# A change to a kernel

A Trainium2 kernel in raw Bass. Each change is traced through the code before it is run; then its result is given, and at the end why.

## The inputs

From the reference program:

~~~python
kernel_name = 'mk_hybrid_d2_jaxref_r4_c755e7'
~~~

The reference program's inputs, by name, type and shape:

~~~text
L0_attn_a_x: float32 [4, 1024, 256]
L0_attn_a_ln_g: float32 [256]
L0_attn_a_ln_b: float32 [256]
L0_attn_a_W_in: float32 [256, 1024]
L0_attn_a_conv_w: float32 [512, 1, 4]
L0_attn_a_conv_b: float32 [512]
L0_attn_a_W_xproj: float32 [512, 48]
L0_attn_a_W_dt: float32 [16, 512]
L0_attn_a_b_dt: float32 [512]
L0_attn_a_A_log: float32 [512, 16]
L0_attn_a_D: float32 [512]
L0_attn_a_W_out: float32 [512, 256]
L0_attn_b_w: float32 [256]
L0_attn_b_u: float32 [256]
L0_attn_b_rk: float32 [256]
L0_attn_b_rv: float32 [256]
L0_attn_b_rr: float32 [256]
L0_attn_b_crk: float32 [256]
L0_attn_b_crr: float32 [256]
L0_attn_b_Wk: float32 [256, 256]
L0_attn_b_Wv: float32 [256, 256]
L0_attn_b_Wr: float32 [256, 256]
L0_attn_b_Wck: float32 [1024, 256]
L0_attn_b_Wcv: float32 [256, 1024]
L0_attn_b_Wcr: float32 [256, 256]
L0_attn_b_ln1_g: float32 [256]
L0_attn_b_ln1_b: float32 [256]
L0_attn_b_ln2_g: float32 [256]
L0_attn_b_ln2_b: float32 [256]
L0_ffn_W_router: float32 [8, 256]
L0_ffn_b_router: float32 [8]
L0_ffn_experts_inter: float32 [8, 256, 1024]
L0_ffn_experts_out: float32 [8, 1024, 256]
L1_attn_a_A_log: float32 [256, 16]
L1_attn_a_D_param: float32 [256]
L1_attn_a_W_delta: float32 [256, 256]
L1_attn_a_b_delta: float32 [256]
L1_attn_a_W_B: float32 [256, 16]
L1_attn_a_W_C: float32 [256, 16]
L1_attn_a_W_router: float32 [256, 4]
L1_attn_a_Wg: float32 [4, 256, 512]
L1_attn_a_Wu: float32 [4, 256, 512]
L1_attn_a_Wd: float32 [4, 512, 256]
L1_attn_a_wn_exp: float32 [4, 512]
L1_attn_a_norm_w: float32 [256]
L1_attn_b_wq: float32 [256, 64]
L1_attn_b_bq: float32 [64]
L1_attn_b_wqc: float32 [64, 128]
L1_attn_b_bqc: float32 [128]
L1_attn_b_wqr: float32 [256, 128]
L1_attn_b_bqr: float32 [128]
L1_attn_b_wkv: float32 [256, 64]
L1_attn_b_bkv: float32 [64]
L1_attn_b_wkr: float32 [256, 128]
L1_attn_b_bkr: float32 [128]
L1_attn_b_wkc: float32 [64, 128]
L1_attn_b_bkc: float32 [128]
L1_attn_b_wv: float32 [64, 256]
L1_attn_b_bv: float32 [256]
L1_attn_b_wo: float32 [256, 256]
L1_attn_b_bo: float32 [256]
L1_ffn_Wr: float32 [256, 16]
L1_ffn_Wg: float32 [16, 256, 128]
L1_ffn_Wu: float32 [16, 256, 128]
L1_ffn_Wd: float32 [16, 128, 256]
L1_ffn_Sg: float32 [256, 256]
L1_ffn_Su: float32 [256, 256]
L1_ffn_Sd: float32 [256, 256]
~~~

## The kernel

This version passes the check below. Parts that the changes do not touch are left out, as marked.

~~~python
import itertools
from contextlib import ExitStack
import numpy as np
import concourse.bass as bass
from concourse import mybir
F32, BF16, I32 = mybir.dt.float32, mybir.dt.bfloat16, mybir.dt.int32
ACT, ALU, AX = mybir.ActivationFunctionType, mybir.AluOpType, mybir.AxisListType
P = 128
NB, L, D = 4, 1024, 256
T_ALL = NB * L
NT = T_ALL // P
DT = D // P
CH = 512
NC = T_ALL // CH
TPC = CH // P
CPB = L // CH
# ... lines 17 to 20 left out
        self.sem, self.base, self.step, self.n = sem, base, step, 0
    def up(self):
        self.n += 1
        return self.sem, self.step
# ... lines 25 to 27 left out
    def at(self, i):
        return self.sem, self.base + (i + 1) * self.step if i >= 0 else 0
# ... lines 30 to 33 left out
class Queue:
    def __init__(self, e):
        self.e, self.seen = e, {}
    def wait_ge(self, sem, value):
        if self.seen.get(sem.name, 0) < value:
            self.e.wait_ge(sem, value)
            self.seen[sem.name] = value
class Core:
    def __init__(self, nc, stack, W, x_in):
        self.nc, self.stack, self.W, self.x_in = nc, stack, W, x_in
        self.V, self.S, self.G, self.T, self.Q = (
            Queue(e) for e in (nc.vector, nc.scalar, nc.gpsimd, nc.tensor, nc.sync))
        self.idle = {"engine": [], "dma": [], "gather": []}
        self.used, self.stage, self.n_sems = [], 0, 0
        self.meet = stack.enter_context(nc.semaphore("stage_end"))
        self.met, self.owed, self.kept = 0, None, None
    def event(self, step=1, of="engine"):
# ... lines 51 to 58 left out
    def events(self, n, step=1, of="engine"):
        return [self.event(step, of) for _ in range(n)]
# ... lines 61 to 81 left out
    def barrier(self):
        self.meet_all()
        for s, of in self.used:
            self.idle[of].append((s.sem, max(s.base, s.total())))
        self.used = []
class Memory:
    def __init__(self, K):
        self.K, self.stack = K, ExitStack()
# ... lines 90 to 106 left out
    for _ in range(n):
        next(side, None)
class LayerNorm:
    def __init__(self, K, M, n, sets=1, tag=""):
        self.K, self.n, self.sets = K, n, sets
# ... lines 112 to 115 left out
        self.step, self.varied, self.rooted, self.applied = K.events(4)
    def vector_stats(self, i, src):
        V, s = self.K.V, i % self.sets
# ... lines 119 to 129 left out
        G, s = self.K.G, i % self.sets
# ... lines 131 to 134 left out
        V, s = self.K.V, i % self.sets
# ... lines 136 to 140 left out
class RowNorm:
    def __init__(self, K, M, again=False, residual=False, tag=""):
        self.K, self.again, self.residual = K, again, residual
# ... lines 144 to 151 left out
        self.step, self.taken, self.g_step, self.made, self.used = K.events(5)
    def vector_stats(self, i, src, tick):
        V = self.K.V
# ... lines 155 to 159 left out
        for t in range(TPC):
            done = V.e.bn_aggr(self.mv[:, t, :], self.st[:, t, :])
        done.then_inc(*self.taken.up())
    def gpsimd_factors(self, i):
        G, eps = self.K.G, LN_EPS
        var, mean = self.mv[:, :, 1], self.mv[:, :, 0]
        G.wait_ge(*self.taken.at(i))
        G.wait_ge(*self.used.at(i - 1))
        G.e.tensor_scalar(self.minus[:], mean, -1.0, None, ALU.mult)
        made = G.e.tensor_scalar(self.ve[:, 0, :], var, eps, None, ALU.add)
# ... lines 170 to 191 left out
class Scan:
    RING, AHEAD = 6, 3
    def __init__(self, K, M, passes, ns, shares, prologue, behind=0):
        self.K, self.M, self.passes, self.ns, self.shares = K, M, passes, ns, shares
# ... lines 196 to 204 left out
        self.decayed, self.fed, self.step, self.scanned, self.carried, self.carried_g = K.events(6)
# ... lines 206 to 213 left out
        return self.carried.at(sum(self.has_next(i) for i in range(g)))
    def carried_g_at(self, g):
        return self.carried_g.at(sum(self.has_next(i) and self.share(i) < 2 for i in range(g)))
    def program(self, begin, unit, end, early=nothing, front=nothing, late=nothing, back=nothing):
        whole = 1 << 30
        Side(early(0)).until(whole)
        first, second = Side(front(0)), Side(early(1))
# ... lines 221 to 256 left out
        V, ns = self.K.V, self.ns
# ... lines 258 to 287 left out
        S, ns = self.K.S, self.ns
# ... lines 289 to 318 left out
        G, ns = self.K.G, self.ns
# ... lines 320 to 348 left out
        T, ns, ident = self.K.T, self.ns, self.K.ident
# ... lines 350 to 373 left out
def mamba_stage(K, W):
    V, S, G, T, Q = K.V, K.S, K.G, K.T, K.Q
    X = K.X
# ... lines 377 to 398 left out
    bank = M.ps("front", [P, 2, CH])
    vec_here, w_in_here, w_here, a_exp, a_ready = *K.events(3, 16, "dma"), *K.events(2)
    step, step_g, normed, turned, h_made, in_made, tap_begun, tapped, hist_made = K.events(9)
    z_copied, late_made, late_added, u_made, z_made, bc_made, rows_made, dtp_made = K.events(8)
    abs_made, soft_exp, log_made, dt_made, dtu_made, out_made, out_added = K.events(7)
# ... lines 404 to 417 left out
    def vector():
# ... lines 419 to 422 left out
        def front(c):
# ... lines 424 to 454 left out
        def back(c):
            yield 13
            x4 = X[:, chunk_tiles(c), :].rearrange("p (a t) e -> p a (t e)", a=2)
            V.wait_ge(*out_made.at(c))
            V.wait_ge(*ln.used.at(c))
            V.e.tensor_tensor(x4, x4, bank[:], ALU.add).then_inc(*out_added.up())
# ... lines 461 to 464 left out
    def scalar():
# ... lines 466 to 471 left out
        def early(c):
# ... lines 473 to 484 left out
            made.then_inc(*ln.used.up())
        def front(c):
# ... lines 487 to 507 left out
            S.wait_ge(*out_made.at(c - 2))
# ... lines 509 to 532 left out
    def gpsimd():
# ... lines 534 to 539 left out
        def front(c):
# ... lines 541 to 568 left out
    def tensor():
# ... lines 570 to 573 left out
        def front(c):
# ... lines 575 to 613 left out
        def back(c):
# ... lines 615 to 622 left out
            made.then_inc(*out_made.up())
            free[:] = [out_added.at(c)] * 2
        T.wait_ge(*a_exp.at(1))
        sc.tensor(skip, u, u_made, front=front, late=late, back=back)
# ... lines 627 to 638 left out
class Routing:
    def __init__(self, K, M, E, logits, within=None, totals=None, normalise=False):
        self.K, self.E, self.normalise = K, E, normalise
# ... lines 642 to 652 left out
        self.step, self.centred, self.raised, self.masked, self.ranked, self.routed = K.events(6)
    def scalar_exp(self):
        S = self.K.S
# ... lines 656 to 658 left out
        T = self.K.T
# ... lines 660 to 664 left out
    def vector_route(self, made):
        K, E = self.K, self.E
        weight, slots = [w[:] for w in K.pick_weight], self.slots
        V, e = K.V, K.V.e
        p, a, b, red, oh = self.p, self.a, self.b, self.red, self.oh
        def then(inst):
            inst.then_inc(*self.step.up())
            V.wait_ge(*self.step.now())
        V.wait_ge(*made)
        then(e.tensor_reduce(red[:], self.logits[:], AX.X, ALU.max))
        e.tensor_tensor(p[:], self.logits[:], last(red[:], E), ALU.subtract).then_inc(*self.centred.up())
        V.wait_ge(*self.raised.at(0))
        then(e.tensor_reduce(red[:], p[:], AX.X, ALU.add))
        then(e.reciprocal(red[:], red[:]))
        then(e.tensor_tensor(p[:], p[:], last(red[:], E), ALU.mult))
        then(e.tensor_scalar(self.rev[:], K.iota[:, 0:E], -1.0, float(E), ALU.mult, ALU.add))
        for i, of in ((0, p), (1, a)):
            then(e.tensor_reduce(weight[i], of[:], AX.X, ALU.max))
            then(e.tensor_tensor(b[:], of[:], last(weight[i], E), ALU.is_equal))
            then(e.tensor_tensor(b[:], b[:], mid(self.rev[:], NT), ALU.mult))
            then(e.tensor_reduce(red[:], b[:], AX.X, ALU.max))
            then(e.tensor_tensor(oh[i][:], b[:], last(red[:], E), ALU.is_equal))
            if i == 0:
                then(e.scalar_tensor_tensor(a[:], oh[0][:], -2.0, p[:], ALU.mult, ALU.add))
        e.tensor_tensor(self.mask[:], oh[0][:], oh[1][:], ALU.add).then_inc(*self.masked.up())
        then(e.memset(self.keep[:], 1.0))
        then(e.memset(self.keep[:, :, 0], 0.0))
        V.wait_ge(*self.ranked.at(0))
        then(e.tensor_copy(self.tot[:], self.totals[:].rearrange("p t e -> p e t")))
        flat = lambda t: t[:].rearrange("p e t -> p (e t)")
        then(e.tensor_tensor_scan(flat(self.cum), flat(self.keep), flat(self.tot), 0.0, ALU.mult, ALU.add))
        then(e.tensor_scalar(self.keep[:], mid(K.iota[:, 0:NT], E), float(P), None, ALU.mult))
        then(e.tensor_tensor(self.small[:], last(self.cum[:, :, NT - 1], NT), self.keep[:], ALU.is_gt))
        then(e.tensor_reduce(self.nt[:], self.small[:], AX.X, ALU.add))
        then(e.memset(self.ones[:], 1.0))
        then(e.tensor_tensor_scan(self.end[:], self.ones[:], self.nt[:], 0.0, ALU.mult, ALU.add))
        then(e.tensor_tensor(self.nt[:], self.end[:], self.nt[:], ALU.subtract))
        then(e.tensor_scalar(self.nt[:], self.nt[:], float(P), None, ALU.mult))
        then(e.tensor_tensor(self.cum[:], self.cum[:], self.tot[:], ALU.subtract))
        then(e.tensor_tensor(a[:], self.within[:], self.cum[:].rearrange("p e t -> p t e"), ALU.add))
        then(e.tensor_tensor(a[:], a[:], mid(self.nt[:], NT), ALU.add))
        for i in range(2):
            then(e.tensor_tensor(b[:], a[:], oh[i][:], ALU.mult))
            then(e.tensor_reduce(slots[:, i, :], b[:], AX.X, ALU.add))
        e.engine_nop().then_inc(*self.routed.up())
    def vector_tiles(self):
        K, E = self.K, self.E
        V, e = K.V, K.V.e
# ... lines 713 to 733 left out
    def __init__(self, K, M, slots, bank, n, work, planes=False):
        self.K, self.slots, self.n, self.planes = K, slots, n, planes
        self.table = bank[:, 0:2 * n].rearrange("p (a n) -> p a n", a=2)
# ... lines 737 to 741 left out
        at, tiles = self.RING * lanes, self.GROUP * 2 * n
# ... lines 743 to 747 left out
        self.rows_at, self.at = M.sb("rows_at", [P, n], I32), M.sb("row_of_place", [P, n])
        self.empty, self.results_at = M.sb("empty_place", [P, n]), M.sb("results_at", [P, n], I32)
        self.here, self.step, self.compared, self.by_lane, self.by_tile, self.summed, self.made = K.event(16, "dma"), *K.events(6)
# ... lines 751 to 756 left out
        V, e = self.K.V, self.K.V.e
# ... lines 758 to 769 left out
        K, V, e = self.K, self.K.V, self.K.V.e
# ... lines 771 to 779 left out
        S = self.K.S
# ... lines 781 to 787 left out
        G = self.K.G
# ... lines 789 to 796 left out
        T, r = self.K.T, g % self.RING
# ... lines 798 to 805 left out
        V = self.K.V
# ... lines 807 to 823 left out
        self.K, self.to = K, to
# ... lines 825 to 833 left out
class Combine:
    def __init__(self, K, M, into, ring, step):
        self.K, self.into, self.ring, self.per = K, into, ring, step
        self.got = [[M.sb(f"gathered{i}_{j}", [P, D]) for j in range(2)] for i in range(ring)]
        self.arrived, self.step, self.added, self.next = K.events(ring, 32, "gather"), K.event(), K.event(), 0
    def gpsimd_gather(self, n):
        G, K = self.K.G, self.K
        for t in range(self.next, min(self.next + n, NT)):
            s = t % self.ring
            G.wait_ge(*self.added.at((t - self.ring) // self.per if t >= self.ring else -1))
# ... lines 844 to 852 left out
    def vector_group(self, k):
        V, K = self.K.V, self.K
        tiles = range(k * self.per, (k + 1) * self.per)
        for i in range(2):
# ... lines 857 to 861 left out
            made.then_inc(*(self.added if i else self.step).up())
            V.wait_ge(*(self.added if i else self.step).now())
# ... lines 864 to 867 left out
        self.K = K
# ... lines 869 to 876 left out
        S, K = self.K.S, self.K
# ... lines 878 to 884 left out
        T = self.K.T
# ... lines 886 to 892 left out
class NormedCombine:
    def __init__(self, K, M, rows, norm_w, room):
        self.K, self.rows, self.norm_w = K, rows, norm_w
# ... lines 896 to 900 left out
        self.step, self.added, self.squared, self.varied, self.rooted, self.scaled, self.done = K.events(7)
    def sync_chunk(self, c):
        self.K.Q.wait_ge(*self.added.at(c - 2))
        self.planes.sync(c)
    def vector_add(self, c):
        V, K = self.K.V, self.K
# ... lines 907 to 914 left out
    def scalar_square(self, c):
        S = self.K.S
        S.wait_ge(*self.added.at(c))
# ... lines 918 to 922 left out
        G, tiles = self.K.G, chunk_tiles(c)
# ... lines 924 to 926 left out
    def vector_chunk(self, c):
        K, V, tiles = self.K, self.K.V, chunk_tiles(c)
# ... lines 929 to 941 left out
        made.then_inc(*self.done.up())
        V.wait_ge(*self.done.at(c))
class Ranks:
    def __init__(self, K, M, E, parts, cap, rows, where, capped, slots=None, place_rows=None):
        self.K, self.E, self.cap, self.rows, self.where, self.capped, self.slots = K, E, cap, rows, where, capped, slots
        self.place_rows = place_rows
        self.part_of, self.first = {}, []
# ... lines 949 to 960 left out
        self.before, self.nt, self.rev = (M.sb(s, [P, E]) for s in ("count_before", "first_row", "reversed_iota"))
        self.step, self.p_made, self.centred, self.raised, self.masked, self.ranked, self.rank_read, self.routed = K.events(8)
        self.scattered = K.events(self.ring, 2 * TPC * 16, "gather")
    def part(self, c):
        i = self.part_of[c]
        if c + 1 < NC and self.part_of[c + 1] == i:
            return None
        return i, self.sizes[i] * TPC, slice(self.first[i] * TPC, (c + 1) * TPC)
# ... lines 969 to 975 left out
        V = self.K.V
# ... lines 977 to 984 left out
    def vector_route(self, c, bank, normalise=False):
        K, V, E, then = self.K, self.K.V, self.E, self.then
# ... lines 987 to 1087 left out
    def scalar_route(self, c, bank):
        S = self.K.S
        i, n, _ = self.part(c)
# ... lines 1091 to 1094 left out
    def gpsimd_route(self, c, bank):
        G, K = self.K.G, self.K
        i, _, tiles = self.part(c)
        for t in range(tiles.start, tiles.stop):
            yield 7
            G.wait_ge(*self.routed.at(i))
            r = t // TPC % self.ring
            for j in range(2):
                G.e.indirect_dma_start(
                    K.sorted_in,
                    bass.IndirectOffsetOnAxis(ap=self.where[j][:, t:t + 1], axis=0),
                    self.rows[r][:, t % TPC, :], None, bounds_check=CAPPED_SLOTS - 1, oob_is_err=False).then_inc(
                    *self.scattered[r].dma())
    def tensor_route(self, c, take):
        T, K, E = self.K.T, self.K, self.E
        i, n, _ = self.part(c)
        yield 6
        T.wait_ge(*self.masked.at(i))
        f = take(3, self.rank_read.at(i))
        for j, ones in enumerate((K.before, K.ones_bf)):
            made = T.e.matmul(f[:, j * n * E:(j + 1) * n * E], ones[:], self.mask[:, 0:n, :].rearrange("p t e -> p (t e)"),
                              start=True, stop=True)
        made.then_inc(*self.ranked.up())
class CappedFront:
    def __init__(self, K, M, W, parts, ring, table_bank=None):
        self.K, self.W = K, W
        self.E, self.cap = 8, -(-T_ALL * 5 // (4 * 8))
        self.ring = ring
        row = D + 2 if table_bank is None else D
        self.xn = [M.sb(f"routed_xn{i}", [P, TPC, row]) for i in range(ring)]
        self.table, slots = None, None
        self.place_rows = M.sb("place_rows", [P, 2 * NT]) if table_bank is None else None
        if table_bank is not None:
# ... lines 1128 to 1134 stand in the diff
        self.normed = self.ln.used
        self.wr, self.rb = M.sb("w_router", [P, DT, self.E]), M.sb("b_router", [P, self.E])
        self.xT = None
        self.here, self.turned, self.xT_made, self.logit_made = K.event(16, "dma"), *K.events(3)
    def sync(self):
# ... lines 1140 to 1142 left out
        if self.table is None:
            Q.e.dma_start(self.place_rows[:], W["const_slot_rows"][:, 0:2 * NT]).then_inc(*self.here.dma())
    def vector(self, c, bank):
        K, V, E, x4 = self.K, self.K.V, self.E, self.K.X[:, chunk_tiles(c), :]
        yield 0
        for _ in self.ln.vector_stats(c, x4, 0):
# ... lines 1149 to 1152 left out
        V.e.tensor_tensor(self.ranks.probs(c), bank(2)[:, 0:TPC * E].rearrange("p (t e) -> p t e", e=E),
                          mid(self.rb[:], TPC), ALU.add).then_inc(*self.ranks.p_made.up())
    def scalar(self, c, bank):
        S, K = self.K.S, self.K
# ... lines 1157 to 1167 left out
        made.then_inc(*self.ln.used.up())
# ... lines 1169 to 1176 left out
    def tensor(self, c, take):
        T, K, E, xn = self.K.T, self.K, self.E, self.xn[c % self.ring]
        for k in range(DT):
            yield 3
            T.wait_ge(*self.normed.at(c))
            f = take(k, self.xT_made.at(DT * c + k))
# ... lines 1183 to 1188 left out
        f = take(2, self.ranks.p_made.at(c))
        for i in range(TPC):
            for k in range(DT):
                made = T.e.matmul(f[:, i * E:(i + 1) * E], self.xT(c)[:, k, i * P:(i + 1) * P], self.wr[:, k, :],
                                  start=k == 0, stop=k == DT - 1)
        made.then_inc(*self.logit_made.up())
    def of(self, engine):
        r = self.ranks
# ... lines 1197 to 1204 stand in the diff
        return [(9 + g - first, g) for g in range(first, end)]
    def vector_place(self, c, bank):
        yield from self.ranks.vector_route(c, bank)
        self.table.vector_split(self.part(c)[2])
        for i, g in self.groups(c):
            yield i
            self.table.vector_group(g)
    def scalar_place(self, c, bank):
        yield from self.ranks.scalar_route(c, bank)
# ... lines 1214 to 1225 left out
class Turns:
    def __init__(self, K, banks):
        self.K, self.banks, self.n = K, banks, {}
        self.free = [None] * len(banks)
    def next(self, engine):
        self.n[engine] = self.n.get(engine, -1) + 1
        return self.n[engine] % len(self.banks)
def front_steps(front, c, engine, turns, routing_only=False):
    mine = {}
    T = front.K.T
    def look(k):
        return turns.banks[mine[k]][:]
    def take(k, until):
        f = mine[k]
        if turns.free[f] is not None:
            T.wait_ge(*turns.free[f])
        turns.free[f] = until
        return turns.banks[f][:]
    chunk, route = front.of(engine)
    bank = take if engine == "T" else look
    sides = [] if routing_only else [Side(chunk(c, bank))]
# ... lines 1247 to 1253 stand in the diff
        yield
def at_ticks(work, ticks):
    done = {}
    for step in work:
        begin, pace = ticks[step]
        yield begin + pace * done.get(step, 0)
        done[step] = done.get(step, 0) + 1
def merged(*works):
    sides = [Side(w) for w in works]
    while any(s.due is not None for s in sides):
        tick = min(s.due for s in sides if s.due is not None)
# ... lines 1265 to 1282 left out
def moe0_stage(K, W):
    M0 = Memory(K)
    front = CappedFront(K, M0, W, (4, 2, 2), NC, M0.ps("table", [P, CH])[:])
    front.sync()
    front.ranks.vector_constants()
    K.owed_front = front, M0, [(c, False) for c in range(NC)]
    moe0_experts(K, W)
def moe0_experts(K, W):
    V, S, G, T, Q = K.V, K.S, K.G, K.T, K.Q
    front, M0, chunks = K.owed_front
    E, I, CAP = front.E, 1024, front.cap
# ... lines 1294 to 1299 left out
    table = front.table
# ... lines 1301 to 1307 left out
    front.xT = lambda c: front_xT
# ... lines 1309 to 1311 left out
    turns = Turns(K, tbank + hb)
    expert_here, stored = K.events(2, 32, "dma"), K.events(4, 16, "gather")
    step, result_rows = K.events(2)
# ... lines 1315 to 1332 left out
    def sync():
        load_expert(0)
        load_expert(1)
        if table is not None:
            table.sync()
            for c in range(NC):
                Q.wait_ge(*front.normed.at(c))
                Q.e.dma_start(K.token_rows.rearrange("(t p) c -> p t c", p=P)[:, chunk_tiles(c), :], front.xn[c][:]).then_inc(
# ... lines 1341 to 1459 left out
    K.owed, K.owed_front = "planes", None
# ... lines 1461 to 1473 left out
class ChannelLane:
    def __init__(self, K, M, i):
        tile = lambda n, shape: M.sb(f"c{i}_{n}", shape)
        self.hh, self.xb = tile("hh", [P, TPC, D]), tile("xb", [P, DT, 1 + CH])
        self.m0, self.mr = (tile(n, [P, DT, CH]) for n in ("m0", "mr"))
        self.scr = self.hh
def rwkv_stage(K, W):
    V, S, G, T, Q = K.V, K.S, K.G, K.T, K.Q
    X = K.X
    HID = 4 * D
    KH = HID // P
    NEG = -1e38
    WD, U, G1, B1, G2, B2 = 0, 1, 7, 8, 9, 10
    SKEW = 12
    M0 = Memory(K)
    moe = CappedFront(K, M0, W, (2, 2, 2, 1, 1), 3)
    M = Memory(K)
    ln, ln2 = RowNorm(K, M, again=True), RowNorm(K, M, tag="2")
    names = ("k", "v", "r", "cr")
    w = {n: M.sb("w_" + n, [P, DT, D]) for n in names}
    w_ck = M.sb("w_ck", [P, DT, HID])
    w_cv = M.sb("w_cv", [P, KH, D])
    vec = M.sb("rwkv_vectors", [P, DT, 12])
    omr = M.sb("one_minus_mix", [P, DT, 12])
    nu = M.sb("minus_u", [P, DT])
    lanes = [MixLane(K, M, i) for i in range(2)]
    channels = [ChannelLane(K, M, i) for i in range(2)]
    kc = M.sb("kc", [P, KH, CH])
    carry = {n: [M.sb(f"carry_{n}{i}", [P, DT, 1]) for i in range(2)] for n in ("xa", "mx", "rr", "pp", "aa", "xb")}
    banks = [M.ps(f"bank{i}", [P, CH]) for i in range(8)]
    turns, products, outputs = Turns(K, banks[0:2]), Turns(K, banks[2:6]), Turns(K, banks[6:8])
# ... lines 1505 to 1511 stand in the diff
    def bank(of, until):
        f = of.next("T")
        if of.free[f] is not None:
            T.wait_ge(*of.free[f])
        of.free[f] = until
        return of.banks[f]
    def look(of, engine):
        return of.banks[of.next(engine)]
    def behind(c, engine):
        if c + 1 < NC:
            yield from front_steps(moe, c, engine, turns)
    def sync():
# ... lines 1524 to 1532 left out
        Q.e.dma_start(w_cv[:], W["rwkv_Wcv_T"].rearrange("(k p) d -> p k d", p=P)).then_inc(*loaded.dma())
# ... lines 1534 to 1536 left out
    def vector():
# ... lines 1538 to 1554 left out
        def chunk(c):
            b, d2, first = lanes[c % 2], channels[c % 2], c % CPB == 0
            x4 = X[:, chunk_tiles(c), :]
            V.wait_ge(*planes.here(c))
            for i in range(2):
                for t in range(TPC):
                    xt = x4[:, t, :]
# ... lines 1562 to 1646 left out
            for i in range(0, TPC, 2):
                f = look(turns, "V")
                V.wait_ge(*turned_y.at(2 * c + i // 2))
                V.e.tensor_tensor(b.xn[:, i:i + 2, :], b.xn[:, i:i + 2, :],
                                  f[:].rearrange("p (a c) -> p a c", a=2), ALU.add).then_inc(*x1_made.up())
            V.wait_ge(*x1_made.at(2 * c + 1))
            for _ in ln2.vector_stats(c, b.xn, 0):
                pass
            x_grown = own(V.e.tensor_tensor(x4, x4, b.xn[:], ALU.add))
            yield
            yield
            yield "free"
            V.wait_ge(*added.at(4 * (c - 2) + 3))
            column("xb", d2.xb, c, 0.0, xb_begun)
            for k in range(DT):
                look(turns, "V")
            yield
            V.wait_ge(*xb_made.at(2 * c + 1))
            save("xb", d2.xb[:, :, CH:], c)
            yield
            for i, (m, to) in enumerate(((5, d2.m0), (6, d2.mr))):
                V.wait_ge(*begun_b.at(2 * c + i))
                for k in range(DT):
                    made = V.e.scalar_tensor_tensor(to[:, k, :], d2.xb[:, k, 1:], vec[:, k, m:m + 1], to[:, k, :],
                                                    ALU.mult, ALU.add)
                made.then_inc(*mixed_b.up())
            yield
            for h in range(KH + 2):
                if h < KH:
                    look(products, "V")
                yield
            outs = []
            for i in range(TPC + 2):
# ... lines 1680 to 1685 stand in the diff
                    V.e.tensor_tensor(x4[:, i - 2, :], x4[:, i - 2, :], scr, ALU.add).then_inc(*added.up())
                if i < TPC:
                    outs.append(look(outputs, "V"))
                yield
            V.wait_ge(*added.at(4 * c + 3))
            yield from behind(c, "V")
        rounds(chunk, NC, SKEW, 2)
    def scalar():
        S.wait_ge(*vec_here.now())
        S.wait_ge(*prepared.at(0))
        def chunk(c):
            b, d2 = lanes[c % 2], channels[c % 2]
            yield
# ... lines 1699 to 1701 left out
            S.wait_ge(*ln2.used.at(c - 2))
# ... lines 1703 to 1706 left out
            made.then_inc(*ln.used.up())
# ... lines 1708 to 1748 left out
            for d in range(DT):
                S.e.activation(b.eb[:, d, :], b.d1[:, d, :], ACT.Sigmoid, bias=nu[:, d:d + 1])
                S.e.activation(b.rr[:, d, :], b.d1[:, d, :], ACT.Sigmoid, bias=vec[:, d, U:U + 1], scale=-1.0)
            S.wait_ge(*taken.at(6 * c + 5))
            S.e.activation(b.sr[:], b.sr[:], ACT.Sigmoid).then_inc(*gates_made.up())
            yield
            yield
            yield
            for i in range(0, TPC, 2):
                look(turns, "S")
            yield
            yield
            S.wait_ge(*ln2.made.at(c))
            S.wait_ge(*added.at(4 * (c - 2) + 3))
            for t in range(TPC):
                made = S.e.activation(d2.hh[:, t, :], b.xn[:, t, :], ACT.Identity,
                                      bias=ln2.addend[:, 0, t:t + 1], scale=ln2.factor[:, 0, t:t + 1])
            made.then_inc(*ln2.used.up())
            yield "free"
            for k in range(DT):
                f = look(turns, "S")
                S.wait_ge(*turned_b.at(2 * c + k))
                S.e.activation(d2.xb[:, k, 1:], f[:], ACT.Identity,
                               bias=vec[:, k, B2:B2 + 1], scale=vec[:, k, G2:G2 + 1]).then_inc(*xb_made.up())
            yield
            S.wait_ge(*xb_begun.at(c))
            S.wait_ge(*xb_made.at(2 * c + 1))
            for m, to in ((5, d2.m0), (6, d2.mr)):
                S.wait_ge(*moe.logit_made.at(c - 2))
                for k in range(DT):
                    made = S.e.activation(to[:, k, :], d2.xb[:, k, 0:CH], ACT.Copy, scale=omr[:, k, m:m + 1])
                made.then_inc(*begun_b.up())
            yield
            yield
            used = []
            for h in range(KH + 2):
                if 1 <= h <= KH:
                    S.wait_ge(*ck_made.at(KH * c + h - 1))
                    S.wait_ge(*out_made.at(TPC * c - 1))
                    S.e.activation(kc[:, h - 1, :], used[h - 1][:], ACT.Relu).then_inc(*relu_made.up())
                if h >= 2:
                    S.wait_ge(*relu_made.at(KH * c + h - 2))
                    S.e.activation(kc[:, h - 2, :], kc[:, h - 2, :], ACT.Square).then_inc(*sq_made.up())
                if h < KH:
                    used.append(look(products, "S"))
                yield
# ... lines 1795 to 1801 stand in the diff
                if i < TPC:
                    used.append(look(outputs, "S"))
                yield
            yield from behind(c, "S")
        rounds(chunk, NC, SKEW, 2)
    def gpsimd():
        def chunk(c):
            b = lanes[c % 2]
            ln.gpsimd_factors(c)
            for _ in range(15):
# ... lines 1812 to 1831 left out
    def tensor():
        T.wait_ge(*loaded.now())
        def chunk(c):
            b, d2 = lanes[c % 2], channels[c % 2]
# ... lines 1836 to 1843 left out
            T.wait_ge(*ln.used.at(c))
# ... lines 1845 to 1869 left out
            T.wait_ge(*ln2.used.at(c))
            to_channels(d2.hh, turned_b, xb_made)
            for _ in range(3):
                yield
            for h in range(KH + 2):
                if h < KH:
                    T.wait_ge(*mixed_b.at(2 * c))
                    f = bank(products, relu_made.at(KH * c + h))
                    for k in range(DT):
                        made = T.e.matmul(f[:], w_ck[:, k, h * P:(h + 1) * P], d2.m0[:, k, :],
                                          start=k == 0, stop=k == DT - 1)
                    made.then_inc(*ck_made.up())
                yield
            for i in range(TPC + 2):
                if i < TPC:
                    T.wait_ge(*mixed_b.at(2 * c + 1))
# ... lines 1886 to 1893 stand in the diff
                    made.then_inc(*out_made.up())
                yield
            yield from behind(c, "T")
        rounds(chunk, NC, SKEW, 2)
    sync()
    gpsimd()
    vector()
    scalar()
    tensor()
    K.meet_all()
    K.owed, K.owed_front = None, (moe, M0, [(NC - 1, False)])
    M.free()
class ExpertTiles:
    RING = 4
    def __init__(self, K, M, tile_expert, known, E, F, w_gu, w_d, banks, rms=False, results_at=None):
        self.K, self.tile_expert, self.known, self.E, self.F, self.rms, self.n = K, tile_expert, known, E, F, rms, 2 * NT + E
# ... lines 1910 to 1926 left out
        Q, K, RING = self.K.Q, self.K, self.RING
# ... lines 1928 to 1931 left out
        G, s = self.K.G, j % self.RING
# ... lines 1933 to 1936 left out
        K, T, F, FK, RING = self.K, self.K.T, self.F, self.F // P, self.RING
# ... lines 1938 to 1974 left out
        S, F, RING = self.K.S, self.F, self.RING
# ... lines 1976 to 2003 left out
        V, F, FK = self.K.V, self.F, self.F // P
# ... lines 2005 to 2024 left out
        G, K, s = self.K.G, self.K, j % self.RING
        G.wait_ge(*self.copied.at(j))
        G.e.indirect_dma_start(K.planes, bass.IndirectOffsetOnAxis(ap=self.results_at[:, j:j + 1], axis=0),
                               self.out[s][:], None, bounds_check=2 * T_ALL - 1, oob_is_err=False).then_inc(
            *self.stored[s].dma())
    def gpsimd(self, gather):
        G = self.K.G
# ... lines 2032 to 2045 left out
def ssm1_stage(K, W):
    V, S, G, T, Q = K.V, K.S, K.G, K.T, K.Q
    X, E, F, NS = K.X, 4, 512, 16
# ... lines 2049 to 2075 left out
    step, step_g, summed_up, added, turned, x_made, bc_made, rows_made, delta_made, abs_made, soft_exp, log_made = K.events(12)
# ... lines 2077 to 2096 left out
    def vector():
# ... lines 2098 to 2106 left out
        def early(c):
            x4 = X[:, chunk_tiles(c), :]
# ... lines 2109 to 2111 left out
            V.e.tensor_tensor(halves, halves, bank[:], ALU.add).then_inc(*added.up())
            yield 11
            V.wait_ge(*added.at(c))
            yield from ln.vector_stats(c, x4, 11)
        def front(c):
# ... lines 2117 to 2167 left out
    def scalar():
# ... lines 2169 to 2174 left out
        def early(c):
# ... lines 2176 to 2184 left out
            made.then_inc(*ln.used.up())
        def front(c):
# ... lines 2187 to 2229 left out
    def gpsimd():
# ... lines 2231 to 2237 left out
        def front(c):
# ... lines 2239 to 2257 left out
    def tensor():
# ... lines 2259 to 2267 left out
        def front(c):
            r = c % 2
            yield 11
            T.wait_ge(*ln.used.at(c))
# ... lines 2272 to 2331 left out
    banks = (M.ps("transposed", [P, CH]), [M.ps(f"gate_up{i}", [P, 2 * CH]) for i in range(2)],
# ... lines 2333 to 2382 left out
def moe1_stage(K, W):
    V, S, G, T, Q = K.V, K.S, K.G, K.T, K.Q
    X, E, F, FS = K.X, 16, 128, 256
# ... lines 2386 to 2403 left out
    MS = Memory(K)
# ... lines 2405 to 2410 left out
    banks = [MS.ps(f"shared{i}", [P, CH]) for i in range(4)]
    shared_here, experts_here, turned, xT_made, logit_made = K.event(64, "dma"), K.event(16, "dma"), K.event(), K.event(), K.event()
    gate_sum, up_sum, gated, up_copied, mid_g, mid_v, out_sum, out_copied, added_g, added_v = K.events(10)
# ... lines 2414 to 2418 left out
    def sync():
# ... lines 2420 to 2428 left out
        for c in range(NC):
# ... lines 2430 to 2435 left out
            Q.wait_ge(*ln.used.at(c))
# ... lines 2437 to 2439 left out
    def vector():
# ... lines 2441 to 2450 left out
        for c in range(NC):
# ... lines 2452 to 2465 left out
            for i in range(0, TPC, 2):
                b = next(pick)
                if c >= BESIDE:
                    xt = X[:, TPC * c + i:TPC * c + i + 2, :]
                    V.wait_ge(*out_sum.at(2 * c + i // 2))
                    V.e.tensor_tensor(xt, xt, b[:].rearrange("p (a c) -> p a c", a=2), ALU.add).then_inc(*added_v.up())
    def scalar():
        def normalise(c):
# ... lines 2474 to 2477 left out
            made.then_inc(*ln.used.up())
# ... lines 2479 to 2493 left out
        for c in range(NC):
# ... lines 2495 to 2497 left out
            for f in range(FK):
                gb, ub = next(pick), next(pick)
                S.wait_ge(*gate_sum.at(FK * c + f))
# ... lines 2501 to 2513 left out
    def gpsimd():
# ... lines 2515 to 2518 left out
        for c in range(BESIDE):
# ... lines 2520 to 2524 left out
            for i in range(0, TPC, 2):
                xt = X[:, TPC * c + i:TPC * c + i + 2, :]
                G.wait_ge(*out_copied.at(2 * c + i // 2))
                G.e.tensor_tensor(xt, xt, copies[:, i // 2, :].rearrange("p (a c) -> p a c", a=2), ALU.add).then_inc(
# ... lines 2529 to 2531 left out
    def tensor():
# ... lines 2533 to 2535 left out
        for c in range(NC):
            for k in range(DT):
                f = next(pick)
                T.wait_ge(*ln.used.at(c))
# ... lines 2540 to 2550 left out
        def shared(c):
            r = c % 2
            for f in range(FK):
                for j, done in enumerate((gate_sum, up_sum)):
# ... lines 2555 to 2559 left out
                    made.then_inc(*done.up())
# ... lines 2561 to 2584 left out
    banks = (M.ps("transposed", [P, CH]), [M.ps(f"gate_up{i}", [P, CH]) for i in range(2)],
# ... lines 2586 to 2600 left out
class Banks:
    def __init__(self):
        self.of = {}
    def place(self, pieces, fixed):
        until, used = [-1, -1, -1], [-1, -1, -1]
# ... lines 2606 to 2611 left out
def attention_stage(K, W):
    V, S, G, T, Q = K.V, K.S, K.G, K.T, K.Q
    X = K.X
# ... lines 2615 to 2617 left out
    KT = L // P
    PAIRS = KT // 2
# ... lines 2620 to 2633 left out
    H = Memory(K)
# ... lines 2635 to 2643 left out
    parts = [H.sb(f"parts{i}", [P, 3, L], BF16) for i in range(3)]
# ... lines 2645 to 2669 left out
    SCORES = [(slice(j, j + CH // n), qt, half, n) for qt, half, n in BLOCKS for j in range(0, NG, CH // n)]
    PER = len(SCORES)
    STEPS = [(hg, qh, kt) for hg in range(2) for qh in range(2) for kt in range(4 * qh + 4)]
# ... lines 2673 to 2758 left out
    def sync():
# ... lines 2760 to 2768 left out
        def stage(b, ct, j):
# ... lines 2770 to 2772 left out
            Q.e.dma_start(dram[j][DT * b + ct].rearrange("a c t -> c a t"), parts[i % 3][:]).then_inc(*staged[i % 3].dma())
# ... lines 2774 to 2807 left out
    def vector():
# ... lines 2809 to 2846 left out
        def maxima(v):
            u, a, late = v
            for i in range(EARLY if late else 0, PER if late or a == 0 else EARLY):
                heads, qt, half, n_keys = SCORES[i]
# ... lines 2851 to 2874 left out
        def project(pairs):
            for t in pairs:
                xt = X[:, 2 * t:2 * t + 2, :]
# ... lines 2878 to 2880 left out
                V.e.tensor_tensor(xt, xt, bank[B.of["project", t]].rearrange("p (a c) -> p a c", a=2), ALU.add).then_inc(
                    *x_done.up())
        def finish(n):
# ... lines 2884 to 2890 left out
            V.wait_ge(*o_turned.at((b - 1) * PAIRS + 2 * qh + 1))
# ... lines 2892 to 2915 left out
    def scalar():
# ... lines 2917 to 2923 left out
        def norm(b):
            for i, c in enumerate(range(b * CPB, (b + 1) * CPB)):
# ... lines 2926 to 2933 left out
                made.then_inc(*ln.used.up())
# ... lines 2935 to 2957 left out
        def rotate(b):
            for j in range(2):
# ... lines 2960 to 2967 left out
                for half in range(2):
                    S.e.dma_start(crossed[half * DC:(half + 1) * DC, :],
                                  act[1][j][(1 - half) * DC:(2 - half) * DC, :]).then_inc(*swapped.dma())
# ... lines 2971 to 2975 left out
        def split(v):
# ... lines 2977 to 2981 left out
            S.e.activation(parts[i % 3][:, 0, :], act[ct][j][:], ACT.Copy).then_inc(*cast0[ct][j].up())
            yield PERIOD * b + SPLIT[ct][j][2]
            S.wait_ge(*rest[ct][j].at(b))
            S.e.activation(parts[i % 3][:, 1, :], act[ct][j][:], ACT.Copy).then_inc(*cast1[ct][j].up())
# ... lines 2986 to 3019 left out
    def gpsimd():
# ... lines 3021 to 3034 left out
        def bias(b):
            for j in range(PAIRS):
                xt = X[:, b * KT + 2 * j:b * KT + 2 * j + 2, :]
                yield BIAS[j]
                G.wait_ge(*b_done.at(0))
                G.e.tensor_tensor(xt, xt, mid(bo[:], 2), ALU.add).then_inc(*biased.up())
# ... lines 3041 to 3053 left out
    def tensor():
        T.wait_ge(*prepared.at(0))
        free = [turned.at(-1)] * len(bank)
        def take(f, until):
# ... lines 3058 to 3068 left out
        def turn(b):
            for i, c in enumerate(range(b * CPB, (b + 1) * CPB)):
                for k in range(DT):
                    yield PERIOD * b + TURN[i][k]
                    T.wait_ge(*ln.used.at(c))
# ... lines 3074 to 3114 left out
        def maxima(v):
            u, a, late = v
            for i in range(EARLY if late else 0, PER if late or a == 0 else EARLY):
                heads, qt, half, n_keys = SCORES[i]
# ... lines 3119 to 3192 left out
        def main(u, beside):
            for s in range(NS):
                n = NS * u + s
                if n < N_STEPS:
                    if s % (NS // 2) == 0:
                        T.wait_ge(*m_stacked[STEPS[s][0]].at(u))
# ... lines 3199 to 3332 left out
~~~

## The check

Each version is built for the chip and then run in the instruction-level simulator with its race detector on. The run must end, and the outputs must be finite and agree with the reference within bounds. A version can fail by a data race, a semaphore race, a deadlock, NaN or inf, wrong values, a read of memory that it has not written, or a refusal by the build. The simulator fills memory that was never written with NaN and refuses most reads of bytes that still belong to an earlier tile. The race detector takes semaphore waits and drains, with what follows from them, as order. Queue order serves between TensorE's matmuls and transposes, except in the row-tile case below; on another engine it does not order a compute instruction's write after an earlier compute instruction's read, whatever the distance. It also counts as data races, when nothing orders them, two engines on one PSUM bank and 32-partition quadrant, reads included; two matmuls from different row tiles of one tiling mode into one bank and quadrant; and two Pool instructions in which different Q7 cores both read or both write the same 16 partitions, the cores being counted from each operand's start partition. A wait on an engine's compute instruction covers its earlier compute instructions. Most reads of SBUF or PSUM bytes last written under another tensor's name are refused, padding included.

## Change 1, to the kernel above

~~~diff
--- before.py
+++ after.py
@@ -1128,7 +1128,7 @@
             slots = M.sb("slots", [P, 2, NT])
             self.table = SlotTable(K, M, slots, table_bank, self.E * self.cap // P, M.sb("one_hots", [P, 3 * 2 ** 11], BF16)[:],
                                    planes=True)
-        self.STEPS = 8 if self.table is None else 15
+        self.STEPS, self.rank_step = (18 + max(parts) * TPC, 10) if self.table is None else (15, 6)
         self.ranks = Ranks(K, M, self.E, parts, self.cap, self.xn, K.pick_row, True, slots, self.place_rows)
         self.part, self.scattered = self.ranks.part, self.ranks.scattered
         self.ln = RowNorm(K, M, tag="_routed")
@@ -1197,8 +1197,20 @@
         if self.table is not None:
             return {"V": (self.vector, self.vector_place), "S": (self.scalar, self.scalar_place),
                     "G": (self.gpsimd, self.gpsimd_place), "T": (self.tensor, self.tensor_place)}[engine]
-        return {"V": (self.vector, r.vector_route), "S": (self.scalar, r.scalar_route),
-                "G": (self.gpsimd, r.gpsimd_route), "T": (self.tensor, r.tensor_route)}[engine]
+        return {"V": (self.vector, self.vector_paced), "S": (self.scalar, r.scalar_route),
+                "G": (self.gpsimd, self.gpsimd_paced), "T": (self.tensor, self.tensor_paced)}[engine]
+    def vector_paced(self, c, bank):
+        done = {5: 0, 11: 0}
+        for step in self.ranks.vector_route(c, bank):
+            first = 5 if step < 7 else self.rank_step + 1
+            yield first + done[first] // 4
+            done[first] += 1
+    def tensor_paced(self, c, take):
+        for _ in self.ranks.tensor_route(c, take):
+            yield self.rank_step
+    def gpsimd_paced(self, c, bank):
+        for t, _ in enumerate(self.ranks.gpsimd_route(c, bank)):
+            yield self.rank_step + 8 + t
     def groups(self, c):
         _, _, tiles = self.part(c)
         first, end = (2 * t // self.table.GROUP for t in (tiles.start, tiles.stop))
@@ -1247,7 +1259,7 @@
     if front.part(c) is not None:
         sides.append(Side(route(c, bank)))
     for i in range(5 if routing_only else 0, front.STEPS):
-        for k in {3: (0, 1), 4: (2,), 6: (3,) if front.part(c) else ()}.get(i, ()):
+        for k in {3: (0, 1), 4: (2,), front.rank_step: (3,) if front.part(c) else ()}.get(i, ()):
             mine[k] = turns.next(engine)
         for side in sides:
             side.until(i)
@@ -1505,7 +1517,7 @@
     loaded, prepared = K.event(16, "dma"), K.event()
     step, xa_begun, turned_a, xa_made, begun, mixed, product, taken, shifted, grown, rr_made = K.events(11)
     logged, parted, raised, bv_made, aa_made, gates_made, ya_made, gated, turned_y, x1_made = K.events(10)
-    xb_begun, turned_b, xb_made, begun_b, mixed_b, ck_made, relu_made, sq_made, out_made, gate_made, prod_made, added = K.events(12)
+    xb_begun, turned_b, xb_made, begun_b, mixed_b, ck_made, relu_made, sq_made, out_made, gate_sum, gate_made, prod_made, added = K.events(13)
     planes, combined, vec_here = Planes(K, lambda c: lanes[c % 2].got), K.event(), K.event(16, "dma")
     moe.xT = lambda c: channels[c % 2].m0
     MIXES = (("k", 2), ("v", 3), ("r", 4))
@@ -1680,6 +1692,7 @@
                 if i >= 2:
                     scr = d2.scr[:, i % 2, :]
                     V.wait_ge(*gate_made.at(TPC * c + i - 2))
+                    V.wait_ge(*out_made.at(TPC * c + i - 2))
                     V.e.tensor_tensor(scr, scr, outs[i - 2][:, D:2 * D], ALU.mult).then_inc(*prod_made.up())
                     V.wait_ge(*prod_made.at(TPC * c + i - 2))
                     V.wait_ge(*x_grown)
@@ -1795,7 +1808,7 @@
             used = []
             for i in range(TPC + 2):
                 if 1 <= i <= TPC:
-                    S.wait_ge(*out_made.at(TPC * c + i - 1))
+                    S.wait_ge(*gate_sum.at(TPC * c + i - 1))
                     S.wait_ge(*turned_b.at(2 * c + 1))
                     S.wait_ge(*added.at(TPC * c + i - 3 if i > 2 else -1))
                     S.e.activation(d2.scr[:, (i - 1) % 2, :], used[i - 1][:, 0:D], ACT.Sigmoid).then_inc(*gate_made.up())
@@ -1886,8 +1899,9 @@
                     T.wait_ge(*sq_made.at(KH * (c + 1) - 1))
                     f = bank(outputs, prod_made.at(TPC * c + i))
                     for k in range(DT):
-                        T.e.matmul(f[:, 0:D], d2.mr[:, k, i * P:(i + 1) * P], w["cr"][:, k, :],
-                                   start=k == 0, stop=k == DT - 1)
+                        made = T.e.matmul(f[:, 0:D], d2.mr[:, k, i * P:(i + 1) * P], w["cr"][:, k, :],
+                                          start=k == 0, stop=k == DT - 1)
+                    made.then_inc(*gate_sum.up())
                     for h in range(KH):
                         made = T.e.matmul(f[:, D:2 * D], kc[:, h, i * P:(i + 1) * P], w_cv[:, h, :],
                                           start=h == 0, stop=h == KH - 1)
~~~

### Trace

1. The hunks, in diff order.
- CappedFront.__init__: `STEPS` and a new `rank_step` become (18 + max(parts)*TPC, 10) without a table and (15, 6) with one.
- `of`: without a table, V, G and T routes are wrapped by `vector_paced`, `gpsimd_paced` and `tensor_paced`, which renumber yields. S keeps `scalar_route`.
- front_steps: the fourth bank turn, `mine[3]`, is taken at `front.rank_step` instead of 6.
- rwkv_stage events: `gate_sum` is added to the tuple and `K.events(12)` becomes 13.
- rwkv vector: a wait on `out_made.at(TPC * c + i - 2)` is added before the product that reads `outs[i - 2][:, D:2 * D]`.
- rwkv scalar: the Sigmoid on `used[i - 1][:, 0:D]` waits on `gate_sum` instead of `out_made`.
- rwkv tensor: the last `cr` matmul into `f[:, 0:D]` increments `gate_sum`; the `w_cv` matmuls into `f[:, D:2*D]` follow.

2. Sizes. NB*L = 4096, so NT = 32, CH = 512, NC = 8, TPC = 4, DT = 2. HID = 1024, so KH = 8. In rwkv_stage the front has parts (2, 2, 2, 1, 1) and no table, so STEPS = 18 + 2*4 = 26 and rank_step = 10. In moe0_stage a table bank is passed, so 15 and 6 remain, the old values.

3. Does the fourth bank turn still precede its use? In front_steps, `mine[3]` is set at i = 10 and then each side runs `until(10)`. `tensor_paced` turns the route's yield 6 into 10, and `tensor_route` calls `take(3, ...)` after it, at i = 10, when `mine[3]` exists. `vector_paced` sends route steps from 7 on to 11 + done // 4, after the turn. On each engine the turn falls at the same i, so the counters in `Turns.n` agree as far as front_steps goes. `routing_only` begins at 5, below 10. The turn is in order.

4. Does the work fit in 26 steps? `gpsimd_paced` yields 18 + t, where t runs to sizes*TPC - 1 = 7 for a part of two chunks: last 25, and the loop's last i is 25. It fits exactly. The count of `vector_route` yields is left out (lines 987 to 1087), as are `scalar_route`'s and `rounds`; the fit of those cannot be counted here.

5. Could the renumbering make a cycle? GpSimd waits for `routed.at(i)`, which Vector makes in its route; Tensor waits for `masked.at(i)` at step 10, made by Vector in the steps before 11 if the left out yields are as the split suggests. The printed lines show no wait of Vector before `masked` on something that Tensor issues after step 10. The rest lies in left out lines.

6. The events. The names are xb_begun, turned_b, xb_made, begun_b, mixed_b, ck_made, relu_made, sq_made, out_made, gate_sum, gate_made, prod_made, added: 13 names against `K.events(13)`. The unpacking works. `gate_sum` has one increment per tile i, on TensorE only, so 4 per chunk. The scalar wait at trip i names index 4c + i - 1: for c = 0, i = 1, index 0, value base + 1; for c = 3, i = 2, index 13, value base + 14; for c = 7, i = 4, index 31, value base + 32, the last increment of 8*4. The counts match and the single incrementing engine leaves no semaphore race.

7. The Vector hunk. The product reads `outs[i - 2][:, D:2*D]`, written by the `w_cv` matmuls. Before, order came through `gate_made`, since the Sigmoid waited on `out_made`. Now `V.wait_ge(*out_made.at(TPC * c + i - 2))` gives it directly. At c = 0, i = 2 it names index 0, the increment of tile 0's last `w_cv` matmul. The half is complete and the writes are ordered. `gate_made` for the same index still orders `scr`. This read closes, and with it bank reuse: `bank(outputs, prod_made.at(...))` makes TensorE wait for the product before it takes the bank again, and the product follows the Sigmoid through `gate_made`.

8. The Scalar hunk. The bank is `banks[6:8]`, each `M.ps(f"bank{i}", [P, CH])` = 512 fp32 columns = 2048 bytes, one whole PSUM bank on 128 partitions. `f[:, 0:D]` holds columns 0 to 255 and `f[:, D:2 * D]` columns 256 to 511 of that same bank. Are the Sigmoid's read and the `w_cv` matmuls' writes kept apart?

9. First trip, c = 0, tile 0. TensorE waits for `sq_made.at(7)`, takes f = banks[6], issues two `cr` matmuls into columns 0 to 255, the second with `made.then_inc(*gate_sum.up())`, and then the loop `for h in range(KH)` issues eight matmuls into columns 256 to 511 of banks[6]. The printed lines put no wait between the two loops. `out_made` rises only after the eighth.

10. ScalarE at i = 1 waits for `gate_sum.at(0)`, `turned_b.at(1)` and `added.at(-1)`. The second is an earlier event of the chunk's transposes; the third has value 0. None follows from a `w_cv` matmul of tile 0. Earlier in its stream ScalarE waited for `out_made.at(TPC * c - 1)`, which concerns the previous chunk. So once the second `cr` matmul is complete, the Sigmoid reads columns 0 to 255 of banks[6] while matmuls 1 to 8 write columns 256 to 511 of it, on all four quadrants.

11. Can another chain order them? In the other direction TensorE would have to wait for `gate_made` or `prod_made` of this tile before the `w_cv` loop; its only wait in `bank` is for the previous user of the bank. For tile 2 on banks[6] that is `prod_made.at(0)`, again the earlier tile. At c = 3, i = 2, the scalar wait for `added.at(12 + 2 - 3 if i > 2 else -1)` is zero; at c = 7, i = 4 it is `added.at(29)`, tile 29 while the read is of tile 31. None covers `out_made` of the tile read. Tile 0 has the pair unordered.

12. Disjoint columns do not help. The Trainium skill's page on PSUM says that a TensorE write and a ScalarE read on one bank and quadrant collide even at disjoint columns, that the hardware neither arbitrates nor stalls, and that the guard must be by bank and quadrant. The check counts such a pair as a data race. Before the change `out_made` put the Sigmoid after the last `w_cv` matmul, and that was the wait removed.

13. Accumulation in the bank. The `w_cv` group opens with start=True, which clears written-bits of the whole bank, but the `cr` group is finished by then and its data stays. No value fault comes from this.

14. Weighing. The pacing changes show no break in printed lines, though `rounds` and parts of the routes are left out, so a cycle there is only a remote possibility. The bank conflict in the output loop follows from printed lines, on the first tile, and on every schedule no wait orders it there. The forecast is a data race on the PSUM bank between the ScalarE Sigmoid and TensorE's `w_cv` matmuls.

Verdict before the run: it fails with a data race (chance of passing: 3 in 100).

### Result

The version failed with a data race.

~~~text
PsumBankConflict: PSUM bank conflict (core 0): Activation READ(s5_bank6) and the earlier PE WRITE(s5_bank6) both use PSUM bank 6, partitions 0-31, and nothing orders them: the earlier instruction is PE instruction #1900 and engine Activation is only synchronized with PE instructions through #1892.
Prior Instruction I-13917 :  PE Matmult out=[dt.float32@s5_bank6_set+256:[[512, 128], [1, 256]]] in=[dt.float32@s5_w_cv_set+1792:[[2048, 128], [1, 256]], dt.float32@s5_kc_set+3584:[[4096, 128], [1, 128]]] start_tensor_calc=False stop_tensor_calc=True tile_size=(128, 128) tile_position=(0, 0)  update:S[engine91]++1
Current Instruction I-12995 : ACT Activation wait:S[engine92]>=1 out=[dt.float32@s5_c0_hh_set:[[1024, 128], [1, 256]]] in=[dt.float32@s5_bank6_set:[[512, 128], [1, 256]], 0, 1, 0] func=ActivationFunctionType.Sigmoid  update:S[engine93]++1
~~~

## Trying a fix

Steps 8 to 12 found it: the ACT Sigmoid reads s5_bank6 once engine92 (`gate_sum`) reaches 1, synchronized through PE #1892, while PE #1900, the eighth `w_cv` matmul, writes columns from 256 and raises engine91. The Sigmoid must wait for `out_made`; only that substituted line is at fault.

~~~diff
--- before.py
+++ after.py
@@ -1809,5 +1809,5 @@
             for i in range(TPC + 2):
                 if 1 <= i <= TPC:
-                    S.wait_ge(*gate_sum.at(TPC * c + i - 1))
+                    S.wait_ge(*out_made.at(TPC * c + i - 1))
                     S.wait_ge(*turned_b.at(2 * c + 1))
                     S.wait_ge(*added.at(TPC * c + i - 3 if i > 2 else -1))
~~~

`out_made` rises with the tile's eighth `w_cv` matmul, so each of the 32 Sigmoids follows all writes of its bank, and `prod_made` guards reuse as before. The paced route and Vector's direct wait stay. `gate_sum` still counts but nothing in the output loop waits for it, which is harmless if the stage end meets TensorE. What remains is the new pacing: a cycle or a misplaced bank turn in left-out route lines could have been hidden, though the printed steps fit the 26. Chance of passing: 88 in 100.

The patched version passed the check.

The run confirms that waiting for `out_made` cures the fault, and that the pacing passes beside it; the patched version was not run on a chip. The order is needed while both halves share a bank. The patch gives up the change's early Sigmoid, the overlap with the `w_cv` matmuls. `gate_sum` is left raised but unawaited in the output loop, and Vector's added `out_made` wait repeats what `gate_made` already implies. The remark on left-out route lines was a guess.

## Why change 1 failed

The rule is by bank and quadrant, not by column; the check and the Trainium skill's PSUM page both state it. Before the change, ScalarE's wait for `out_made` kept the halves apart in time.

A chip is exposed too: the same page reports `PSUM_COLLISION` for TensorE-write with ScalarE-read on one bank and quadrant, on every execute of a test in which the two streams were made to overlap, with colliding readers mostly getting wrong data. This kernel on a chip: not run.

The trace in hindsight. The forecast was right, and steps 9 to 12 decided it. The recounts hold: 13 event names, 26 steps with the last at 25, `added.at(29)` against tile 31. Steps 4 and 5 rested partly on left-out lines (`vector_route`'s yields, `rounds`). The failing run did not clear the new pacing; the patched version keeps every pacing line and passes, so the cycle that step 14 called a remote possibility is not there in the checked run.

To carry over. When a reader's wait is moved to an earlier event of the same producer, list what that engine still writes into the same PSUM bank and quadrant after the new event. Disjoint columns do not separate two engines.
